# DLRM tower: five PSUM work banks, a deeper one-hot ring, staging buffers that share SBUF, row ids kept in PSUM, and a new order of gathered-row transposes, select matmuls, layer-1 chunks and evacuations

A Trainium2 kernel in raw Bass, reviewed for correctness before it was run.

## The reference

~~~python
import numpy as np
import jax
import jax.numpy as jnp
def _softmax(x, axis=-1):
    return jax.nn.softmax(x, axis=axis)
def _gelu(x):
    return jax.nn.gelu(x, approximate=True)
def _silu(x):
    return jax.nn.silu(x)
def _sigmoid(x):
    return jax.nn.sigmoid(x)
def _layernorm(x, axis=-1, eps=1e-05):
    m = jnp.mean(x, axis=axis, keepdims=True)
    v = jnp.var(x, axis=axis, keepdims=True)
    return (x - m) / jnp.sqrt(v + eps)
def _scatter_add(tgt, idx, src, axis=0):
    return tgt.at[idx].add(src)
def _segment_sum(src, seg, n):
    return jax.ops.segment_sum(src, seg, n)
kernel_name = 'mk_dlrm_tower_d1_rec_r8_9b7a50'
def setup_inputs(seed: int=0):
    np.random.seed(seed)
    _w = jnp.asarray
    def _rec_inputs():
        import jax
        import jax.numpy as jnp
        _tk = jax.random.key(seed)
        ids = jnp.stack([jax.random.randint(jax.random.fold_in(_tk, 200 + f), (2048,), 0, v, jnp.int32) for f, v in enumerate([1250, 1250, 125000, 1250, 1000, 1250, 12500, 1000, 1250, 1000, 1250, 1000, 1000, 1250, 1250, 1000, 1250, 12500, 12500, 12500, 1000, 1250, 12500, 1250, 1000, 12500, 12500])], axis=1)
        tbl_0 = 0.05 * jax.random.normal(jax.random.fold_in(_tk, 500 + 0), (1250, 128), jnp.float32)
        tbl_1 = 0.05 * jax.random.normal(jax.random.fold_in(_tk, 500 + 1), (1250, 128), jnp.float32)
        tbl_2 = 0.05 * jax.random.normal(jax.random.fold_in(_tk, 500 + 2), (125000, 128), jnp.float32)
        tbl_3 = 0.05 * jax.random.normal(jax.random.fold_in(_tk, 500 + 3), (1250, 128), jnp.float32)
        tbl_4 = 0.05 * jax.random.normal(jax.random.fold_in(_tk, 500 + 4), (1000, 128), jnp.float32)
        tbl_5 = 0.05 * jax.random.normal(jax.random.fold_in(_tk, 500 + 5), (1250, 128), jnp.float32)
        tbl_6 = 0.05 * jax.random.normal(jax.random.fold_in(_tk, 500 + 6), (12500, 128), jnp.float32)
        tbl_7 = 0.05 * jax.random.normal(jax.random.fold_in(_tk, 500 + 7), (1000, 128), jnp.float32)
        tbl_8 = 0.05 * jax.random.normal(jax.random.fold_in(_tk, 500 + 8), (1250, 128), jnp.float32)
        tbl_9 = 0.05 * jax.random.normal(jax.random.fold_in(_tk, 500 + 9), (1000, 128), jnp.float32)
        tbl_10 = 0.05 * jax.random.normal(jax.random.fold_in(_tk, 500 + 10), (1250, 128), jnp.float32)
        tbl_11 = 0.05 * jax.random.normal(jax.random.fold_in(_tk, 500 + 11), (1000, 128), jnp.float32)
        tbl_12 = 0.05 * jax.random.normal(jax.random.fold_in(_tk, 500 + 12), (1000, 128), jnp.float32)
        tbl_13 = 0.05 * jax.random.normal(jax.random.fold_in(_tk, 500 + 13), (1250, 128), jnp.float32)
        tbl_14 = 0.05 * jax.random.normal(jax.random.fold_in(_tk, 500 + 14), (1250, 128), jnp.float32)
        tbl_15 = 0.05 * jax.random.normal(jax.random.fold_in(_tk, 500 + 15), (1000, 128), jnp.float32)
        tbl_16 = 0.05 * jax.random.normal(jax.random.fold_in(_tk, 500 + 16), (1250, 128), jnp.float32)
        tbl_17 = 0.05 * jax.random.normal(jax.random.fold_in(_tk, 500 + 17), (12500, 128), jnp.float32)
        tbl_18 = 0.05 * jax.random.normal(jax.random.fold_in(_tk, 500 + 18), (12500, 128), jnp.float32)
        tbl_19 = 0.05 * jax.random.normal(jax.random.fold_in(_tk, 500 + 19), (12500, 128), jnp.float32)
        tbl_20 = 0.05 * jax.random.normal(jax.random.fold_in(_tk, 500 + 20), (1000, 128), jnp.float32)
        tbl_21 = 0.05 * jax.random.normal(jax.random.fold_in(_tk, 500 + 21), (1250, 128), jnp.float32)
        tbl_22 = 0.05 * jax.random.normal(jax.random.fold_in(_tk, 500 + 22), (12500, 128), jnp.float32)
        tbl_23 = 0.05 * jax.random.normal(jax.random.fold_in(_tk, 500 + 23), (1250, 128), jnp.float32)
        tbl_24 = 0.05 * jax.random.normal(jax.random.fold_in(_tk, 500 + 24), (1000, 128), jnp.float32)
        tbl_25 = 0.05 * jax.random.normal(jax.random.fold_in(_tk, 500 + 25), (12500, 128), jnp.float32)
        tbl_26 = 0.05 * jax.random.normal(jax.random.fold_in(_tk, 500 + 26), (12500, 128), jnp.float32)
        _rk = jax.random.fold_in(_tk, 7)
        r_bottom_mlp_out = 4.13588e-05 + 0.999923 * jax.random.normal(jax.random.fold_in(_rk, 101), (2048, 128), jnp.float32)
        W_top1 = 0.0405887 * jax.random.normal(jax.random.fold_in(_tk, 801), (607, 512), jnp.float32)
        W_top2 = 0.0441942 * jax.random.normal(jax.random.fold_in(_tk, 802), (512, 256), jnp.float32)
        W_top3 = 0.0625 * jax.random.normal(jax.random.fold_in(_tk, 803), (256, 1), jnp.float32)
        b_top1 = jnp.zeros((512,), jnp.float32)
        b_top2 = jnp.zeros((256,), jnp.float32)
        return (r_bottom_mlp_out, ids, tbl_0, tbl_1, tbl_2, tbl_3, tbl_4, tbl_5, tbl_6, tbl_7, tbl_8, tbl_9, tbl_10, tbl_11, tbl_12, tbl_13, tbl_14, tbl_15, tbl_16, tbl_17, tbl_18, tbl_19, tbl_20, tbl_21, tbl_22, tbl_23, tbl_24, tbl_25, tbl_26, W_top1, b_top1, W_top2, b_top2, W_top3)
    r_bottom_mlp_out, ids, tbl_0, tbl_1, tbl_2, tbl_3, tbl_4, tbl_5, tbl_6, tbl_7, tbl_8, tbl_9, tbl_10, tbl_11, tbl_12, tbl_13, tbl_14, tbl_15, tbl_16, tbl_17, tbl_18, tbl_19, tbl_20, tbl_21, tbl_22, tbl_23, tbl_24, tbl_25, tbl_26, W_top1, b_top1, W_top2, b_top2, W_top3 = _rec_inputs()
    def _L0_rec_setup():
        import jax, jax.numpy as jnp
        import numpy as np
        NUM_FEATURES = 27
        def _tril_indices(F):
            idx = []
            for i in range(F):
                for j in range(i):
                    idx.append(i * F + j)
            return np.asarray(idx, dtype=np.int32)
        TRIL_IDX = _tril_indices(NUM_FEATURES)
        key = jax.random.key(seed)
        k1, k2 = jax.random.split(key)
        B, F, D = (8192, NUM_FEATURES, 128)
        features = jax.random.normal(k1, (B, F, D), dtype=jnp.float32)
        bottom_mlp_out = jax.random.normal(k2, (B, D), dtype=jnp.float32)
        return {'features': features, 'bottom_mlp_out': bottom_mlp_out}
    _L0_rec_all = _L0_rec_setup()
    _L0_rec_in = {k: v for k, v in _L0_rec_all.items() if k in ()}
    del _L0_rec_all
    return {'r_bottom_mlp_out': r_bottom_mlp_out, 'ids': ids, 'tbl_0': tbl_0, 'tbl_1': tbl_1, 'tbl_2': tbl_2, 'tbl_3': tbl_3, 'tbl_4': tbl_4, 'tbl_5': tbl_5, 'tbl_6': tbl_6, 'tbl_7': tbl_7, 'tbl_8': tbl_8, 'tbl_9': tbl_9, 'tbl_10': tbl_10, 'tbl_11': tbl_11, 'tbl_12': tbl_12, 'tbl_13': tbl_13, 'tbl_14': tbl_14, 'tbl_15': tbl_15, 'tbl_16': tbl_16, 'tbl_17': tbl_17, 'tbl_18': tbl_18, 'tbl_19': tbl_19, 'tbl_20': tbl_20, 'tbl_21': tbl_21, 'tbl_22': tbl_22, 'tbl_23': tbl_23, 'tbl_24': tbl_24, 'tbl_25': tbl_25, 'tbl_26': tbl_26, 'W_top1': W_top1, 'b_top1': b_top1, 'W_top2': W_top2, 'b_top2': b_top2, 'W_top3': W_top3}
def reference(r_bottom_mlp_out, ids, tbl_0, tbl_1, tbl_2, tbl_3, tbl_4, tbl_5, tbl_6, tbl_7, tbl_8, tbl_9, tbl_10, tbl_11, tbl_12, tbl_13, tbl_14, tbl_15, tbl_16, tbl_17, tbl_18, tbl_19, tbl_20, tbl_21, tbl_22, tbl_23, tbl_24, tbl_25, tbl_26, W_top1, b_top1, W_top2, b_top2, W_top3):
    import jax
    import jax.numpy as jnp
    def _L0_rec_ref(features, bottom_mlp_out):
        import jax, jax.numpy as jnp
        import numpy as np
        NUM_FEATURES = 27
        def _tril_indices(F):
            idx = []
            for i in range(F):
                for j in range(i):
                    idx.append(i * F + j)
            return np.asarray(idx, dtype=np.int32)
        TRIL_IDX = _tril_indices(NUM_FEATURES)
        B = features.shape[0]
        F = features.shape[1]
        interactions = jnp.einsum('bfd,bgd->bfg', features, features)
        interactions = interactions.reshape(B, F * F)
        x = interactions[:, TRIL_IDX]
        return jnp.concatenate([bottom_mlp_out, x], axis=1)
    e = jnp.stack([tbl_0[ids[:, 0]], tbl_1[ids[:, 1]], tbl_2[ids[:, 2]], tbl_3[ids[:, 3]], tbl_4[ids[:, 4]], tbl_5[ids[:, 5]], tbl_6[ids[:, 6]], tbl_7[ids[:, 7]], tbl_8[ids[:, 8]], tbl_9[ids[:, 9]], tbl_10[ids[:, 10]], tbl_11[ids[:, 11]], tbl_12[ids[:, 12]], tbl_13[ids[:, 13]], tbl_14[ids[:, 14]], tbl_15[ids[:, 15]], tbl_16[ids[:, 16]], tbl_17[ids[:, 17]], tbl_18[ids[:, 18]], tbl_19[ids[:, 19]], tbl_20[ids[:, 20]], tbl_21[ids[:, 21]], tbl_22[ids[:, 22]], tbl_23[ids[:, 23]], tbl_24[ids[:, 24]], tbl_25[ids[:, 25]], tbl_26[ids[:, 26]]], axis=1)
    z = _L0_rec_ref(e, r_bottom_mlp_out)
    z = z.reshape(z.shape[0], -1)
    h = jnp.concatenate([z, r_bottom_mlp_out], axis=1)
    h = jnp.maximum(h @ W_top1 + b_top1, 0.0)
    h = jnp.maximum(h @ W_top2 + b_top2, 0.0)
    y = h @ W_top3
    return y
_drawn_inputs = setup_inputs
def setup_inputs(seed=0):
    import zlib
    import numpy as np
    out = dict(_drawn_inputs(seed))
    spreads = {'b_top1': (0.0, 0.1), 'b_top2': (0.0, 0.1)}
    factors = {'tbl_0': 4.819,
     'tbl_1': 5.021,
     'tbl_2': 4.639,
     'tbl_3': 4.193,
     'tbl_4': 4.854,
     'tbl_5': 4.245,
     'tbl_6': 4.813,
     'tbl_7': 4.144,
     'tbl_8': 4.621,
     'tbl_9': 4.993,
     'tbl_10': 4.418,
     'tbl_11': 4.547,
     'tbl_12': 4.575,
     'tbl_13': 4.317,
     'tbl_14': 4.791,
     'tbl_15': 4.975,
     'tbl_16': 4.67,
     'tbl_17': 4.959,
     'tbl_18': 4.199,
     'tbl_19': 4.349,
     'tbl_20': 4.445,
     'tbl_21': 4.916,
     'tbl_22': 4.785,
     'tbl_23': 4.954,
     'tbl_24': 4.453,
     'tbl_25': 5.05,
     'tbl_26': 4.662}
    for name, (base, spread) in spreads.items():
        noise = np.random.default_rng([zlib.crc32(name.encode()), seed]).standard_normal(out[name].shape)
        drawn = base * np.exp(spread * noise) if base else spread * noise
        out[name] = jnp.asarray(drawn.astype(out[name].dtype))
    for name, factor in factors.items():
        out[name] = (out[name] * factor).astype(out[name].dtype)
    return out
~~~

## The kernel before

This version passed the check below.

~~~python
from contextlib import ExitStack
import concourse.bass as bass
from concourse import mybir
F32 = mybir.dt.float32
F32R = mybir.dt.float32r
I32 = mybir.dt.int32
U32 = mybir.dt.uint32
ALU = mybir.AluOpType
ACT = mybir.ActivationFunctionType
P = 128
QUADS = 4
QS = P // QUADS
HALF = 2 * P
BANK = 512
BANKS = 4
SELECTED = 10
SPAN = 8
RING = 3
TILE_SLOTS = 2
STAGE = 3
def table_chunks(rows):
    chunks = -(-rows // P)
    while rows % chunks:
        chunks += 1
    return rows // chunks, chunks
def dlrm_tower(nc, bottom, ids, sel_ids, gather_tables, select_tables, w_top1, b_top1, w_top2, b_top2, w_top3, out):
    B, D = bottom.shape
    NGA, NSEL = len(gather_tables), len(select_tables)
    NF = NGA + NSEL
    HALVES = B // HALF
    TILES = 2 * HALVES
    PAIRS = NF * (NF - 1) // 2
    H1, H2 = w_top1.shape[1], w_top2.shape[1]
    M1, M2 = H1 // P, H2 // P
    QN = HALF // QUADS
    assert D == P and w_top1.shape[0] == D + PAIRS + D and NF < QS and M1 == 4 and M2 == 2
    NG = NF - 1
    PAIR_ROWS = [min(P, PAIRS - a) for a in range(0, PAIRS, P)]
    CH = len(PAIR_ROWS)
    X_ORDER = [CH] + list(reversed(range(CH)))
    X_ROWS = PAIR_ROWS + [D]
    PACKS = []
    for f in range(1, NF):
        k, g = f * (f - 1) // 2, 0
        while g < f:
            n = min(f - g, P - k % P)
            PACKS.append((f, g, n, k // P, k % P))
            k, g = k + n, g + n
    PACKS.sort(key=lambda pack: -pack[3])
    PACKS_OF = [len([pack for pack in PACKS if pack[3] == c]) for c in range(CH)]
    POOL_PACKS_OF = [len([pack for pack in PACKS[2::3] if pack[3] == c]) for c in range(CH)]
    assert CH == 3
    NGR = -(-NGA // 4)
    GROUPS = [list(range(g * NGA // NGR, (g + 1) * NGA // NGR)) for g in range(NGR)]
    shapes = sorted({t.shape[0] for t in select_tables})
    FOURS = []
    for rows in shapes:
        of_shape = [i for i in range(NSEL) if select_tables[i].shape[0] == rows]
        FOURS += [(of_shape[a:a + 4],) + table_chunks(rows) for a in range(0, len(of_shape), 4)]
    K = FOURS[0][1]
    assert all(k == K for _, k, _ in FOURS) and all(four[-1] - four[0] == len(four) - 1 for four, _, _ in FOURS)
    CHUNKS = [table_chunks(t.shape[0])[1] for t in select_tables]
    CHUNK_AT = [sum(CHUNKS[:i]) for i in range(NSEL)]
    TABLE_ORDER = [i for four, _, _ in FOURS for i in four]
    TWOS = [(four[a:a + 2], k, chunks) for four, k, chunks in FOURS for a in range(0, len(four), 2)]
    SETS = [TWOS] + [FOURS] * (HALVES - 1)
    ONEHOTS = [[(j, c) for j, (_, _, chunks) in enumerate(sets) for c in range(chunks)] for sets in SETS]
    OH_AT = [sum(len(one) for one in ONEHOTS[:h]) for h in range(HALVES + 1)]
    ROW_IDS = sorted({c for _, _, c in FOURS})
    ROW_AT = {c: sum(x for x in ROW_IDS if x < c) for c in ROW_IDS}
    GRAMS = P // QUADS // SPAN
    TWO = QUADS // 2
    SIDE = P // 2
    ROWS = SIDE + TWO * NF
    COLS = TWO * NG
    EARLY = min(NGR, len(TWOS) - 1)
    SET_START = [four[0] for four, _, _ in TWOS]
    use, fill, used, upto = {}, {}, [0] * BANKS, {}
    def take(*key):
        n = use["next"] = use.get("next", -1) + 1
        use[key] = (n % BANKS, used[n % BANKS])
        used[n % BANKS] += 1
        if key[0] != "select":
            fill[key] = len(fill) + 1
        upto[key] = list(used)
    def take_mlp(h, *layers):
        for layer in layers:
            for m in range({"mlp1": 2, "mlp2": M2, "mlp3": 1}[layer]):
                take(layer, h, m)
    for h in range(HALVES):
        for j, (four, _, _) in enumerate(SETS[h]):
            for b in range(-(-len(four) // 2)):
                take("select", h, j, b)
            if h == 0 and 0 < j <= EARLY:
                take("rows", 0, j - 1)
        for g in range(0 if h else EARLY, NGR):
            take("rows", 2 * h, g)
        if h:
            take_mlp(h - 1, "mlp1")
        take("bottom", h)
        for g in range(NGR):
            take("rows", 2 * h + 1, g)
        if h:
            take_mlp(h - 1, "mlp2", "mlp3")
    take_mlp(HALVES - 1, "mlp1", "mlp2", "mlp3")
    ids_v = ids.rearrange("(n p) f -> p n f", p=P)
    bottom_v = bottom.rearrange("(m b p) d -> m p b d", b=HALF // P, p=P)
    out_v = out.rearrange("(m s t b) one -> m t s (b one)", s=QUADS, t=2, b=QS)
    grams = nc.dram_tensor("grams", [TILES, QUADS, NF, NG, QS], F32, kind="Internal").ap()
    with ExitStack() as ctx:
        def sb(name, shape, dt=F32):
            return ctx.enter_context(nc.sbuf_tensor(name, shape, dt))
        def sem(name):
            return ctx.enter_context(nc.semaphore(name))
        ident = sb("ident", [P, P])
        row_id = sb("row_id", [P, sum(ROW_IDS)], I32)
        row_idf = sb("row_idf", [P, sum(ROW_IDS)])
        ids_all = sb("ids_all", [P, TILES, NGA], I32)
        ids_bc = sb("ids_bc", [P, NSEL, HALF], I32)
        onehot = sb("onehot", [P, RING, 4 * HALF], F32R)
        tab_hi = sb("tab_hi", [P, sum(CHUNKS), D], F32R)
        tab_lo = sb("tab_lo", [P, sum(CHUNKS), D], F32R)
        emb = sb("emb", [P, TILE_SLOTS, NGA, D])
        embT = sb("embT", [P, 2, P, NF])
        inter = sb("inter", [P, COLS, QS])
        stages = sb("stages", [P, 2 * max(CHUNKS) * D])
        packed = sb("packed", [P, CH, HALF])
        bot = sb("bot", [P, HALF // P, D])
        x_hi = sb("x_hi", [P, CH + 1, HALF], F32R)
        x_lo = sb("x_lo", [P, CH + 1, HALF], F32R)
        w1_hi = sb("w1_hi", [P, CH + 1, H1], F32R)
        w1_lo = sb("w1_lo", [P, CH + 1, H1], F32R)
        w2 = sb("w2", [P, M1, H2])
        w3 = sb("w3", [P, M2])
        b1 = sb("b1", [P, M1])
        b2 = sb("b2", [P, M2])
        h1 = sb("h1", [P, M1, HALF])
        h2 = sb("h2", [P, M2, HALF])
        y = sb("y", [1, HALF])
        longest, short = max(CHUNKS) * D, min(CHUNKS) * D
        stage = [stages[:, 0:longest], h1[:, :, :].rearrange("p m n -> p (m n)"), stages[:, longest:2 * longest]]
        assert short <= M1 * HALF and all(CHUNKS[i] * D <= short for n, i in enumerate(TABLE_ORDER) if n % STAGE == 1)
        w1_raw = [h1[:, :, :].rearrange("p m n -> p (m n)").rearrange("p (c n) -> p c n", n=H1),
                  h2[:, :, :].rearrange("p (o m) n -> p o (m n)", o=1)]
        w1_bot = [packed[:, 0:2, :].rearrange("p c n -> p (c n)"), h2[:, :, :].rearrange("p m n -> p (m n)")]
        work = ctx.enter_context(nc.psum_tensor("work", [P, BANKS, BANK], F32))
        gram = ctx.enter_context(nc.psum_tensor("gram", [P, 2, SPAN, SIDE], F32))
        ids_loaded = [sem("ids_loaded_first"), sem("ids_loaded_rest")]
        ids_bc_first = [sem(f"ids_bc_first_{j}") for j in range(len(TWOS))]
        ids_bc_loaded = sem("ids_bc_loaded")
        row_id_ready = sem("row_id_ready")
        row_idf_ready = sem("row_idf_ready")
        ident_zeroed = sem("ident_zeroed")
        ident_ready = sem("ident_ready")
        gram_zeroed = sem("gram_zeroed")
        table_staged = [sem(f"table_staged_{i}") for i in range(STAGE)]
        table_hi = sem("table_hi")
        table_lo = sem("table_lo")
        w1_bot_loaded = sem("w1_bot_loaded")
        w1_loaded = sem("w1_loaded")
        w1_bot_summed = sem("w1_bot_summed")
        w1_hi_ready = sem("w1_hi_ready")
        w1_split = sem("w1_split")
        weights_loaded = sem("weights_loaded")
        gathered = [[sem(f"gathered_{t}_{g}") for g in range(NGR)] for t in range(TILE_SLOTS)]
        onehot_ready = sem("onehot_ready")
        onehot_used = sem("onehot_used")
        filled = sem("filled")
        freed = [sem(f"freed_{b}") for b in range(BANKS)]
        grammed = sem("grammed")
        extracted = sem("extracted")
        stored = sem("stored")
        packs_loaded = [sem(f"packs_loaded_{c}") for c in range(CH)]
        packs_pool = [sem(f"packs_pool_{c}") for c in range(CH)]
        packed_hi_ready = sem("packed_hi_ready")
        packed_split = sem("packed_split")
        bot_loaded = sem("bot_loaded")
        bottom_hi_ready = sem("bottom_hi_ready")
        y_stored = sem("y_stored")
        block = ctx.enter_context(nc.Block())
        def bank(*key):
            return work[:, use[key][0], :]
        def is_filled(eng, *key):
            eng.wait_ge(filled, fill[key])
        def is_freed(eng, *key):
            eng.wait_ge(freed[use[key][0]], use[key][1] + 1)
        def freeing(*key):
            return freed[use[key][0]]
        def by_tile(*key):
            return bank(*key)[:, 0:HALF].rearrange("d (s t b) -> d t s b", s=QUADS, t=2)
        def load_packs(eng, t, packs, loaded):
            for f, g, n, c, k in packs:
                eng.dma_start(packed[k:k + n, c, t % 2 * P:(t % 2 + 1) * P].rearrange("k (s n) -> k s n", s=QUADS),
                              grams[t, :, f, g:g + n, :].rearrange("s k n -> k s n")).then_inc(loaded[c], 16)
        @block.sync
        def _(sp):
            sp.dma_start(ids_all[:, 0:2, :], ids_v[:, 0:2, :]).then_inc(ids_loaded[0], 16)
            for n, i in enumerate(TABLE_ORDER):
                if n >= STAGE:
                    sp.wait_ge(table_lo, n - STAGE + 1)
                k, chunks = table_chunks(select_tables[i].shape[0])
                for part in (slice(0, k // 16 * 16), slice(k // 16 * 16, k)):
                    sp.dma_start(stage[n % STAGE][part, 0:chunks * D],
                                 select_tables[i].rearrange("(p c) d -> p (c d)", c=chunks)[part, :]).then_inc(table_staged[n % STAGE], 16)
                if i in SET_START:
                    j = SET_START.index(i)
                    two = slice(i, i + len(TWOS[j][0]))
                    sp.dma_start(ids_bc[:, two, :], sel_ids[0][:, two, :].to_broadcast([P, len(TWOS[j][0]), HALF])).then_inc(ids_bc_first[j], 16)
                if n == 3:
                    sp.dma_start(ids_all[:, 2:, :], ids_v[:, 2:, :]).then_inc(ids_loaded[1], 16)
            sp.dma_start(bot[:, :, :], bottom_v[0]).then_inc(bot_loaded, 16)
            sp.wait_ge(w1_split, 1)
            for c, k in enumerate(PAIR_ROWS):
                sp.dma_start(w1_raw[c // 2][0:k, c % 2, :], w_top1[D + c * P:D + c * P + k, :]).then_inc(w1_loaded, 16)
            def store(t):
                sp.wait_ge(extracted, (t + 1) * GRAMS)
                for q in range(QUADS):
                    row, col = q // TWO * SIDE + q % TWO * NF, q % TWO * NG
                    sp.dma_start(grams[t, q, 1:NF, :, :], inter[row + 1:row + NF, col:col + NG, :]).then_inc(stored, 16)
                sp.wait_ge(stored, 16 * QUADS * (t + 1))
            for h in range(HALVES):
                if h + 1 < HALVES:
                    sp.wait_ge(onehot_ready, OH_AT[h + 1])
                    sp.dma_start(ids_bc[:, :, :], sel_ids[h + 1].to_broadcast([P, NSEL, HALF])).then_inc(ids_bc_loaded, 16)
                store(2 * h)
                if h:
                    sp.wait_ge(packed_split, CH * h)
                load_packs(sp, 2 * h, PACKS, packs_loaded)
                if h + 1 < HALVES:
                    is_filled(sp, "bottom", h)
                    sp.dma_start(bot[:, :, :], bottom_v[h + 1]).then_inc(bot_loaded, 16)
                store(2 * h + 1)
                load_packs(sp, 2 * h + 1, PACKS if h + 1 < HALVES else PACKS[0::3], packs_loaded)
            sp.wait_ge(y_stored, 16 * HALVES)
        @block.gpsimd
        def _(pool):
            for c in ROW_IDS:
                pool.iota(row_id[:, ROW_AT[c]:ROW_AT[c] + c], pattern=[[1, c]], base=0, channel_multiplier=c).then_inc(row_id_ready, 1)
            pool.wait_ge(ident_zeroed, 1)
            pool.affine_select(out=ident[:, :], in_=ident[:, :], compare_op=ALU.not_equal, fill=1.0,
                               base=0, pattern=[[-1, P]], channel_multiplier=1).then_inc(ident_ready, 1)
            pool.wait_ge(ids_loaded[0], 16)
            for t in range(TILES):
                if t == 2:
                    pool.wait_ge(ids_loaded[1], 16)
                for g, features in enumerate(GROUPS):
                    if t >= TILE_SLOTS:
                        is_filled(pool, "rows", t - TILE_SLOTS, g)
                    for f in features:
                        pool.indirect_dma_start(
                            out=emb[:, t % TILE_SLOTS, f, :], out_offset=None, in_=gather_tables[f],
                            in_offset=bass.IndirectOffsetOnAxis(ap=ids_all[:, t, f:f + 1].bitcast(U32), axis=0),
                        ).then_inc(gathered[t % TILE_SLOTS][g], 16)
            pool.wait_ge(packed_split, CH * (HALVES - 1))
            pool.wait_ge(stored, 16 * QUADS * TILES)
            load_packs(pool, TILES - 1, PACKS[2::3], packs_pool)
        @block.tensor
        def _(pe):
            def take_bank(*key):
                b, n = use[key]
                if n:
                    pe.wait_ge(freed[b], n)
                return work[:, b, :]
            def select(h, j):
                four, k, chunks = SETS[h][j]
                banks = [take_bank("select", h, j, b) for b in range(-(-len(four) // 2))]
                for c in range(chunks):
                    at = OH_AT[h] + ONEHOTS[h].index((j, c))
                    pe.wait_ge(onehot_ready, at + 1)
                    for i, f in enumerate(four):
                        if h == 0 and c == 0:
                            pe.wait_ge(table_lo, TABLE_ORDER.index(f) + 1)
                        out = banks[i // 2][:, i % 2 * HALF:(i % 2 + 1) * HALF]
                        for part in (tab_hi, tab_lo):
                            mm = nc.tensor.matmul(out, part[0:k, CHUNK_AT[f] + c, :], onehot[0:k, at % RING, i * HALF:(i + 1) * HALF],
                                                  start=(c == 0 and i % 2 == 0 and part is tab_hi),
                                                  stop=(c == chunks - 1 and part is tab_lo), skip_group_check=True)
                    mm.then_inc(onehot_used, 1)
            def rows(t, groups):
                for g in groups:
                    features = GROUPS[g]
                    pe.wait_ge(gathered[t % TILE_SLOTS][g], (t // TILE_SLOTS + 1) * 16 * len(features))
                    out = take_bank("rows", t, g)
                    for j, f in enumerate(features):
                        last = nc.tensor.transpose(out[:, j * P:(j + 1) * P], emb[:, t % TILE_SLOTS, f, :], ident[:, :])
                    last.then_inc(filled, 1)
            def products(t, us):
                for b, n in enumerate(upto["rows", t, NGR - 1]):
                    pe.wait_ge(freed[b], n)
                for u in us:
                    n = t * GRAMS + u
                    if n == 0:
                        pe.wait_ge(gram_zeroed, 1)
                    if n >= 2:
                        pe.wait_ge(extracted, n - 1)
                    for q in range(SPAN):
                        a = (u * SPAN + q) * QUADS
                        for side in range(2):
                            two = embT[:, t % 2, a + side * TWO:a + (side + 1) * TWO, :]
                            last = nc.tensor.matmul(gram[side * SIDE:side * SIDE + TWO * NF, n % 2, q, 0:COLS], two.rearrange("d s f -> d (s f)"),
                                                    two[:, :, 0:NG], start=True, stop=True)
                    last.then_inc(grammed, 1)
            def bottom_rows(h):
                pe.wait_ge(bot_loaded, (h + 1) * 16)
                out = take_bank("bottom", h)
                for b in range(HALF // P):
                    last = nc.tensor.transpose(out[:, b * P:(b + 1) * P], bot[:, b, :], ident[:, :])
                last.then_inc(filled, 1)
            def mlp1(h):
                if h == 0:
                    pe.wait_ge(w1_split, 3)
                blocks = [take_bank("mlp1", h, m // 2)[:, m % 2 * HALF:(m % 2 + 1) * HALF] for m in range(M1)]
                for n, c in enumerate(X_ORDER):
                    k = X_ROWS[c]
                    if c == CH:
                        is_freed(pe, "bottom", h)
                    else:
                        pe.wait_ge(packed_split, h * CH + n)
                    for m, out in enumerate(blocks):
                        cols = slice(m * P, (m + 1) * P)
                        nc.tensor.matmul(out, w1_hi[0:k, c, cols], x_hi[0:k, c, :], start=(n == 0 and m % 2 == 0), stop=False, skip_group_check=True)
                        nc.tensor.matmul(out, w1_hi[0:k, c, cols], x_lo[0:k, c, :], start=False, stop=False, skip_group_check=True)
                        last = nc.tensor.matmul(out, w1_lo[0:k, c, cols], x_hi[0:k, c, :], start=False, stop=(n == CH), skip_group_check=True)
                        if n == CH and m % 2:
                            last.then_inc(filled, 1)
            def mlp2(h):
                if h == 0:
                    pe.wait_ge(weights_loaded, 16 * 4)
                for m in range(M2):
                    out = take_bank("mlp2", h, m)[:, 0:HALF]
                    for c in range(M1):
                        if m == 0:
                            is_freed(pe, "mlp1", h, c // 2)
                        last = nc.tensor.matmul(out, w2[:, c, m * P:(m + 1) * P], h1[:, c, :], start=(c == 0), stop=(c == M1 - 1))
                    last.then_inc(filled, 1)
            def mlp3(h):
                out = take_bank("mlp3", h, 0)[0:1, 0:HALF]
                for c in range(M2):
                    is_freed(pe, "mlp2", h, c)
                    last = nc.tensor.matmul(out, w3[:, c:c + 1], h2[:, c, :], start=(c == 0), stop=(c == M2 - 1))
                last.then_inc(filled, 1)
            pe.wait_ge(ident_ready, 1)
            for h in range(HALVES):
                for j in range(len(SETS[h])):
                    select(h, j)
                    if h == 0 and 0 < j <= EARLY:
                        rows(0, [j - 1])
                rows(2 * h, range(0 if h else EARLY, NGR))
                products(2 * h, range(GRAMS))
                if h:
                    mlp1(h - 1)
                bottom_rows(h)
                rows(2 * h + 1, range(NGR))
                if h:
                    mlp2(h - 1)
                products(2 * h + 1, range(2))
                if h:
                    mlp3(h - 1)
                products(2 * h + 1, range(2, GRAMS))
            mlp1(HALVES - 1)
            mlp2(HALVES - 1)
            mlp3(HALVES - 1)
        def rows_out(eng, copy, t, g):
            f, k = GROUPS[g][0], len(GROUPS[g])
            is_filled(eng, "rows", t, g)
            copy(embT[:, t % 2, :, f:f + k],
                 bank("rows", t, g)[:, 0:k * P].rearrange("d (f n) -> d n f", n=P)).then_inc(freeing("rows", t, g), 1)
        @block.vector
        def _(dve):
            dve.memset(ident[:, :], 0.0).then_inc(ident_zeroed, 1)
            dve.memset(gram[P // QUADS:SIDE, :, :, :], 0.0).then_inc(gram_zeroed, 1)
            dve.wait_ge(row_id_ready, len(ROW_IDS))
            nc.vector.tensor_copy(row_idf[:, :], row_id[:, :]).then_inc(row_idf_ready, 1)
            dve.wait_ge(row_idf_ready, 1)
            def split_table(n):
                i = TABLE_ORDER[n]
                rows = slice(CHUNK_AT[i], CHUNK_AT[i] + CHUNKS[i])
                dve.wait_ge(table_hi, n + 1)
                nc.vector.tensor_tensor(tab_lo[0:K, rows, :].rearrange("p c d -> p (c d)"), stage[n % STAGE][0:K, 0:CHUNKS[i] * D],
                                        tab_hi[0:K, rows, :].rearrange("p c d -> p (c d)").bitcast(F32), ALU.subtract).then_inc(table_lo, 1)
            def one_hot(h, n):
                j, c = ONEHOTS[h][n]
                four, k, chunks = SETS[h][j]
                at = OH_AT[h] + n
                if h == 0 and c == 0:
                    dve.wait_ge(ids_bc_first[j], 16)
                elif n == 0:
                    dve.wait_ge(ids_bc_loaded, 16 * h)
                if at >= RING:
                    dve.wait_ge(onehot_used, at - RING + 1)
                nc.vector.tensor_scalar(onehot[0:k, at % RING, 0:len(four) * HALF],
                                        ids_bc[0:k, four[0]:four[-1] + 1, :].rearrange("p i n -> p (i n)"),
                                        row_idf[0:k, ROW_AT[chunks] + c:ROW_AT[chunks] + c + 1], None, ALU.is_equal).then_inc(onehot_ready, 1)
            def split_w1_bottom():
                dve.wait_ge(w1_bot_loaded, 32)
                nc.vector.tensor_tensor(w1_bot[0], w1_bot[0], w1_bot[1], ALU.add).then_inc(w1_bot_summed, 1)
                dve.wait_ge(w1_bot_summed, 1)
                nc.vector.tensor_copy(w1_hi[:, CH, :], w1_bot[0]).then_inc(w1_hi_ready, 1)
                dve.wait_ge(w1_hi_ready, 1)
                nc.vector.tensor_tensor(w1_lo[:, CH, :], w1_bot[0], w1_hi[:, CH, :].bitcast(F32), ALU.subtract).then_inc(w1_split, 1)
            def split_w1():
                dve.wait_ge(w1_loaded, 16 * CH)
                parts = [(PAIR_ROWS[1], slice(0, 2), w1_raw[0]), (PAIR_ROWS[2], slice(2, 3), w1_raw[1])]
                for k, cs, raw in parts:
                    nc.vector.tensor_copy(w1_hi[0:k, cs, :], raw[0:k, :, :]).then_inc(w1_hi_ready, 1)
                for n, (k, cs, raw) in enumerate(parts):
                    dve.wait_ge(w1_hi_ready, n + 2)
                    nc.vector.tensor_tensor(w1_lo[0:k, cs, :], raw[0:k, :, :], w1_hi[0:k, cs, :].bitcast(F32), ALU.subtract).then_inc(w1_split, 1)
            def split_packed(h):
                for n, c in enumerate(X_ORDER[1:]):
                    k = X_ROWS[c]
                    dve.wait_ge(packed_hi_ready, h * CH + n + 1)
                    nc.vector.tensor_tensor(x_lo[0:k, c, :], packed[0:k, c, :], x_hi[0:k, c, :].bitcast(F32), ALU.subtract).then_inc(packed_split, 1)
            def split_bottom(h):
                dve.wait_ge(bottom_hi_ready, h + 1)
                nc.vector.tensor_tensor(x_lo[:, CH, :].rearrange("d (t s b) -> d t s b", t=2, s=QUADS), by_tile("bottom", h),
                                        x_hi[:, CH, :].bitcast(F32).rearrange("d (t s b) -> d t s b", t=2, s=QUADS), ALU.subtract).then_inc(freeing("bottom", h), 1)
            tables = 0
            for h in range(HALVES):
                for n, (j, c) in enumerate(ONEHOTS[h]):
                    if h == 0 and c == 0:
                        for _ in TWOS[j][0]:
                            split_table(tables)
                            tables += 1
                    one_hot(h, n)
                if h:
                    for g in range(1, NGR, 2):
                        rows_out(dve, nc.vector.tensor_copy, 2 * h, g)
                if h:
                    split_packed(h - 1)
                else:
                    split_w1_bottom()
                    split_w1()
                split_bottom(h)
                for g in range(1, NGR, 2):
                    rows_out(dve, nc.vector.tensor_copy, 2 * h + 1, g)
            split_packed(HALVES - 1)
        @block.scalar
        def _(act):
            def round_tables(j):
                for i in TWOS[j][0]:
                    n, rows = TABLE_ORDER.index(i), slice(CHUNK_AT[i], CHUNK_AT[i] + CHUNKS[i])
                    act.wait_ge(table_staged[n % STAGE], 32 * (n // STAGE + 1))
                    nc.scalar.copy(tab_hi[0:K, rows, :].rearrange("p c d -> p (c d)"), stage[n % STAGE][0:K, 0:CHUNKS[i] * D]).then_inc(table_hi, 1)
            def load_weights():
                act.dma_start(w1_bot[0], w_top1[0:D, :]).then_inc(w1_bot_loaded, 16)
                act.dma_start(w1_bot[1], w_top1[D + PAIRS:, :]).then_inc(w1_bot_loaded, 16)
                act.dma_start(w2[:, :, :], w_top2.rearrange("(c p) n -> p c n", p=P)).then_inc(weights_loaded, 16)
                with nc.allow_non_contiguous_dma(reason="a few hundred elements"):
                    act.dma_start(w3[:, :], w_top3.rearrange("(c p) one -> p (c one)", p=P)).then_inc(weights_loaded, 16)
                    act.dma_start(b1[:, :], b_top1.rearrange("(c p) -> p c", p=P)).then_inc(weights_loaded, 16)
                    act.dma_start(b2[:, :], b_top2.rearrange("(c p) -> p c", p=P)).then_inc(weights_loaded, 16)
            def select_out(h, j):
                four, k, chunks = SETS[h][j]
                act.wait_ge(onehot_used, OH_AT[h] + max(x for x, one in enumerate(ONEHOTS[h]) if one[0] == j) + 1)
                for b in range(-(-len(four) // 2)):
                    two = four[2 * b:2 * b + 2]
                    f, n = NGA + two[0], len(two)
                    nc.scalar.copy(embT[:, :, :, f:f + n], bank("select", h, j, b)[:, 0:n * HALF].rearrange("d (f i p) -> d i p f", f=n, p=P)
                                   ).then_inc(freeing("select", h, j, b), 1)
            def extract(t, u):
                n = t * GRAMS + u
                act.wait_ge(grammed, n + 1)
                if t:
                    act.wait_ge(stored, 16 * QUADS * t)
                nc.scalar.copy(inter[0:ROWS, :, u * SPAN:(u + 1) * SPAN],
                               gram[0:ROWS, n % 2, :, 0:COLS].rearrange("f q g -> f g q")).then_inc(extracted, 1)
            def round_packed(h):
                if h:
                    is_filled(act, "mlp1", h - 1, 1)
                for c in X_ORDER[1:]:
                    k = X_ROWS[c]
                    by_pool = POOL_PACKS_OF[c] if h + 1 == HALVES else 0
                    act.wait_ge(packs_loaded[c], 16 * (2 * PACKS_OF[c] * (h + 1) - by_pool))
                    if by_pool:
                        act.wait_ge(packs_pool[c], 16 * by_pool)
                    nc.scalar.copy(x_hi[0:k, c, :], packed[0:k, c, :]).then_inc(packed_hi_ready, 1)
            def round_bottom(h):
                is_filled(act, "bottom", h)
                nc.scalar.copy(x_hi[:, CH, :].rearrange("d (t s b) -> d t s b", t=2, s=QUADS), by_tile("bottom", h)).then_inc(bottom_hi_ready, 1)
            def relu1(h):
                if h == 0:
                    act.wait_ge(weights_loaded, 16 * 4)
                for m in range(M1):
                    if m % 2 == 0:
                        is_filled(act, "mlp1", h, m // 2)
                    last = nc.scalar.activation(h1[:, m, :], bank("mlp1", h, m // 2)[:, m % 2 * HALF:(m % 2 + 1) * HALF], ACT.Relu, bias=b1[:, m:m + 1])
                    if m % 2:
                        last.then_inc(freeing("mlp1", h, m // 2), 1)
            def relu2(h):
                for m in range(M2):
                    is_filled(act, "mlp2", h, m)
                    nc.scalar.activation(h2[:, m, :], bank("mlp2", h, m)[:, 0:HALF], ACT.Relu, bias=b2[:, m:m + 1]).then_inc(freeing("mlp2", h, m), 1)
            def result(h):
                is_filled(act, "mlp3", h, 0)
                if h:
                    act.wait_ge(y_stored, 16 * h)
                nc.scalar.copy(y[:, :], bank("mlp3", h, 0)[0:1, 0:HALF]).then_inc(freeing("mlp3", h, 0), 1)
                is_freed(act, "mlp3", h, 0)
                act.dma_start(out_v[h], y[:, :].rearrange("o (t s b) -> o t s b", t=2, s=QUADS)).then_inc(y_stored, 16)
            for h in range(HALVES):
                if h:
                    act.wait_ge(grammed, 2 * h * GRAMS)
                if h == 0:
                    round_tables(0)
                    round_tables(1)
                for j in range(len(SETS[h])):
                    select_out(h, j)
                    if h == 0:
                        if j + 2 < len(TWOS):
                            round_tables(j + 2)
                        elif j + 2 == len(TWOS):
                            load_weights()
                        if 0 < j <= EARLY:
                            rows_out(act, nc.scalar.copy, 0, j - 1)
                for g in range(0, NGR, 2) if h else range(EARLY, NGR):
                    rows_out(act, nc.scalar.copy, 2 * h, g)
                extract(2 * h, 0)
                if h:
                    round_packed(h - 1)
                for u in range(1, GRAMS):
                    extract(2 * h, u)
                if h:
                    relu1(h - 1)
                round_bottom(h)
                for g in range(0, NGR, 2):
                    rows_out(act, nc.scalar.copy, 2 * h + 1, g)
                if h:
                    relu2(h - 1)
                for u in range(GRAMS):
                    extract(2 * h + 1, u)
                    if h and u == 1:
                        result(h - 1)
            last = HALVES - 1
            act.wait_ge(packed_split, CH * last)
            act.wait_ge(stored, 16 * QUADS * TILES)
            load_packs(act, TILES - 1, PACKS[1::3], packs_loaded)
            round_packed(last)
            relu1(last)
            relu2(last)
            result(last)
NF = 27
D = 128
def kernel(**inputs):
    import numpy as _np
    import concourse.bacc as _bacc
    from concourse import mybir as _mybir
    from concourse.bass_utils import run_bass_kernel_spmd as _run
    nc = _bacc.Bacc("TRN2", target_bir_lowering=False, num_devices=1)
    arrays = {}
    def take(name, a):
        a = _np.ascontiguousarray(a)
        arrays[f"in_{name}"] = a
        return nc.dram_tensor(f"in_{name}", a.shape, _mybir.dt.from_np(a.dtype), kind="ExternalInput").ap()
    by_rows = sorted(range(NF), key=lambda f: (inputs[f"tbl_{f}"].shape[0], f))
    selected = sorted(by_rows[:SELECTED])
    gathered = sorted(by_rows[SELECTED:])
    order = gathered + selected
    w = _np.asarray(inputs["W_top1"])
    pairs = [(max(order[f], order[g]), min(order[f], order[g])) for f in range(NF) for g in range(f)]
    at = [D + a * (a - 1) // 2 + b for a, b in pairs]
    w = _np.concatenate([w[:D], w[_np.array(at)], w[D + len(at):]])
    ids = _np.asarray(inputs["ids"])
    ids = ids.reshape(-1, QUADS, HALF // P, QS, NF).transpose(0, 2, 3, 1, 4).reshape(ids.shape)
    sel_ids = ids[:, selected].reshape(-1, HALF, SELECTED).transpose(0, 2, 1)
    sel_ids = _np.concatenate([sel_ids, _np.zeros_like(sel_ids[:1])])[:, None]
    args = [take("bottom", inputs["r_bottom_mlp_out"]), take("ids", ids[:, gathered]), take("sel_ids", sel_ids),
            [take(f"tbl_{f}", inputs[f"tbl_{f}"]) for f in gathered],
            [take(f"tbl_{f}", inputs[f"tbl_{f}"]) for f in selected], take("W_top1", w)]
    args += [take(n, inputs[n]) for n in ("b_top1", "W_top2", "b_top2", "W_top3")]
    out = nc.dram_tensor("out_0", (ids.shape[0], 1), F32, kind="ExternalOutput").ap()
    dlrm_tower(nc, *args, out)
    r = _run(nc, [arrays], core_ids=[0])
    return r.results[0]["out_0"]
~~~

## The change

The change aims to keep TensorE busier in each half. The gathered-row transposes move in among the select matmuls, so ScalarE evacuates them while later selects run, and the bottom chunk of layer 1 is issued ahead of the Gram products. A fifth work bank and a five-deep one-hot ring give this order slack. SBUF is paid for by staging tables in `inter` and in a shared `misc` buffer that later holds `packed`, `bot` and `y`. The one-hot compare becomes a `tensor_tensor` against row ids in PSUM, so that it stays out of the two-port mode that locks GpSimd out.

~~~diff
--- before.py
+++ after.py
@@ -11,12 +11,12 @@
 QUADS = 4
 QS = P // QUADS
 HALF = 2 * P
 BANK = 512
-BANKS = 4
+BANKS = 5
 SELECTED = 10
 SPAN = 8
-RING = 3
+RING = 5
 TILE_SLOTS = 2
 STAGE = 3
 def table_chunks(rows):
     chunks = -(-rows // P)
@@ -72,9 +72,13 @@
     TWO = QUADS // 2
     SIDE = P // 2
     ROWS = SIDE + TWO * NF
     COLS = TWO * NG
-    EARLY = min(NGR, len(TWOS) - 1)
+    def rows_behind(h, j):
+        if h:
+            return range(NGR) if j == max(0, len(FOURS) - 2) else range(0)
+        return range(j - 1, NGR if j == len(TWOS) - 1 else j) if 0 < j <= NGR else range(0)
+    assert len(TWOS) - 1 <= NGR
     SET_START = [four[0] for four, _, _ in TWOS]
     use, fill, used, upto = {}, {}, [0] * BANKS, {}
     def take(*key):
         n = use["next"] = use.get("next", -1) + 1
@@ -90,12 +94,10 @@
     for h in range(HALVES):
         for j, (four, _, _) in enumerate(SETS[h]):
             for b in range(-(-len(four) // 2)):
                 take("select", h, j, b)
-            if h == 0 and 0 < j <= EARLY:
-                take("rows", 0, j - 1)
-        for g in range(0 if h else EARLY, NGR):
-            take("rows", 2 * h, g)
+            for g in rows_behind(h, j):
+                take("rows", 2 * h, g)
         if h:
             take_mlp(h - 1, "mlp1")
         take("bottom", h)
         for g in range(NGR):
@@ -113,20 +115,17 @@
         def sem(name):
             return ctx.enter_context(nc.semaphore(name))
         ident = sb("ident", [P, P])
         row_id = sb("row_id", [P, sum(ROW_IDS)], I32)
-        row_idf = sb("row_idf", [P, sum(ROW_IDS)])
         ids_all = sb("ids_all", [P, TILES, NGA], I32)
         ids_bc = sb("ids_bc", [P, NSEL, HALF], I32)
         onehot = sb("onehot", [P, RING, 4 * HALF], F32R)
         tab_hi = sb("tab_hi", [P, sum(CHUNKS), D], F32R)
         tab_lo = sb("tab_lo", [P, sum(CHUNKS), D], F32R)
         emb = sb("emb", [P, TILE_SLOTS, NGA, D])
         embT = sb("embT", [P, 2, P, NF])
         inter = sb("inter", [P, COLS, QS])
-        stages = sb("stages", [P, 2 * max(CHUNKS) * D])
-        packed = sb("packed", [P, CH, HALF])
-        bot = sb("bot", [P, HALF // P, D])
+        misc = sb("misc", [P, (CH + 2) * HALF])
         x_hi = sb("x_hi", [P, CH + 1, HALF], F32R)
         x_lo = sb("x_lo", [P, CH + 1, HALF], F32R)
         w1_hi = sb("w1_hi", [P, CH + 1, H1], F32R)
         w1_lo = sb("w1_lo", [P, CH + 1, H1], F32R)
@@ -135,16 +134,20 @@
         b1 = sb("b1", [P, M1])
         b2 = sb("b2", [P, M2])
         h1 = sb("h1", [P, M1, HALF])
         h2 = sb("h2", [P, M2, HALF])
-        y = sb("y", [1, HALF])
+        packed = misc[:, 0:CH * HALF].rearrange("p (c n) -> p c n", c=CH)
+        bot = misc[:, CH * HALF:(CH + 1) * HALF].rearrange("p (b d) -> p b d", d=D)
+        y = misc[0:1, (CH + 1) * HALF:]
         longest, short = max(CHUNKS) * D, min(CHUNKS) * D
-        stage = [stages[:, 0:longest], h1[:, :, :].rearrange("p m n -> p (m n)"), stages[:, longest:2 * longest]]
+        stage = [inter[:, :, :].rearrange("p c n -> p (c n)"), h1[:, :, :].rearrange("p m n -> p (m n)"), misc]
+        assert longest <= COLS * QS and longest <= (CH + 2) * HALF and D * (HALF // P) == HALF
         assert short <= M1 * HALF and all(CHUNKS[i] * D <= short for n, i in enumerate(TABLE_ORDER) if n % STAGE == 1)
         w1_raw = [h1[:, :, :].rearrange("p m n -> p (m n)").rearrange("p (c n) -> p c n", n=H1),
                   h2[:, :, :].rearrange("p (o m) n -> p o (m n)", o=1)]
         w1_bot = [packed[:, 0:2, :].rearrange("p c n -> p (c n)"), h2[:, :, :].rearrange("p m n -> p (m n)")]
         work = ctx.enter_context(nc.psum_tensor("work", [P, BANKS, BANK], F32))
+        row_idf = ctx.enter_context(nc.psum_tensor("row_idf", [P, sum(ROW_IDS)], F32))
         gram = ctx.enter_context(nc.psum_tensor("gram", [P, 2, SPAN, SIDE], F32))
         ids_loaded = [sem("ids_loaded_first"), sem("ids_loaded_rest")]
         ids_bc_first = [sem(f"ids_bc_first_{j}") for j in range(len(TWOS))]
         ids_bc_loaded = sem("ids_bc_loaded")
@@ -207,8 +210,9 @@
                     two = slice(i, i + len(TWOS[j][0]))
                     sp.dma_start(ids_bc[:, two, :], sel_ids[0][:, two, :].to_broadcast([P, len(TWOS[j][0]), HALF])).then_inc(ids_bc_first[j], 16)
                 if n == 3:
                     sp.dma_start(ids_all[:, 2:, :], ids_v[:, 2:, :]).then_inc(ids_loaded[1], 16)
+            sp.wait_ge(table_lo, NSEL)
             sp.dma_start(bot[:, :, :], bottom_v[0]).then_inc(bot_loaded, 16)
             sp.wait_ge(w1_split, 1)
             for c, k in enumerate(PAIR_ROWS):
                 sp.dma_start(w1_raw[c // 2][0:k, c % 2, :], w_top1[D + c * P:D + c * P + k, :]).then_inc(w1_loaded, 16)
@@ -305,14 +309,17 @@
                 out = take_bank("bottom", h)
                 for b in range(HALF // P):
                     last = nc.tensor.transpose(out[:, b * P:(b + 1) * P], bot[:, b, :], ident[:, :])
                 last.then_inc(filled, 1)
-            def mlp1(h):
+            def mlp1(h, chunks):
                 if h == 0:
                     pe.wait_ge(w1_split, 3)
-                blocks = [take_bank("mlp1", h, m // 2)[:, m % 2 * HALF:(m % 2 + 1) * HALF] for m in range(M1)]
-                for n, c in enumerate(X_ORDER):
-                    k = X_ROWS[c]
+                if X_ORDER[0] in chunks:
+                    for b in range(2):
+                        take_bank("mlp1", h, b)
+                blocks = [bank("mlp1", h, m // 2)[:, m % 2 * HALF:(m % 2 + 1) * HALF] for m in range(M1)]
+                for c in chunks:
+                    k, n = X_ROWS[c], X_ORDER.index(c)
                     if c == CH:
                         is_freed(pe, "bottom", h)
                     else:
                         pe.wait_ge(packed_split, h * CH + n)
@@ -342,23 +349,23 @@
             pe.wait_ge(ident_ready, 1)
             for h in range(HALVES):
                 for j in range(len(SETS[h])):
                     select(h, j)
-                    if h == 0 and 0 < j <= EARLY:
-                        rows(0, [j - 1])
-                rows(2 * h, range(0 if h else EARLY, NGR))
+                    rows(2 * h, rows_behind(h, j))
+                if h:
+                    mlp1(h - 1, X_ORDER[:1])
                 products(2 * h, range(GRAMS))
                 if h:
-                    mlp1(h - 1)
+                    mlp1(h - 1, X_ORDER[1:])
                 bottom_rows(h)
                 rows(2 * h + 1, range(NGR))
                 if h:
                     mlp2(h - 1)
                 products(2 * h + 1, range(2))
                 if h:
                     mlp3(h - 1)
                 products(2 * h + 1, range(2, GRAMS))
-            mlp1(HALVES - 1)
+            mlp1(HALVES - 1, X_ORDER)
             mlp2(HALVES - 1)
             mlp3(HALVES - 1)
         def rows_out(eng, copy, t, g):
             f, k = GROUPS[g][0], len(GROUPS[g])
@@ -387,11 +394,12 @@
                 elif n == 0:
                     dve.wait_ge(ids_bc_loaded, 16 * h)
                 if at >= RING:
                     dve.wait_ge(onehot_used, at - RING + 1)
-                nc.vector.tensor_scalar(onehot[0:k, at % RING, 0:len(four) * HALF],
+                width = len(four) * HALF
+                nc.vector.tensor_tensor(onehot[0:k, at % RING, 0:width],
                                         ids_bc[0:k, four[0]:four[-1] + 1, :].rearrange("p i n -> p (i n)"),
-                                        row_idf[0:k, ROW_AT[chunks] + c:ROW_AT[chunks] + c + 1], None, ALU.is_equal).then_inc(onehot_ready, 1)
+                                        row_idf[0:k, ROW_AT[chunks] + c:ROW_AT[chunks] + c + 1].to_broadcast([k, width]), ALU.is_equal).then_inc(onehot_ready, 1)
             def split_w1_bottom():
                 dve.wait_ge(w1_bot_loaded, 32)
                 nc.vector.tensor_tensor(w1_bot[0], w1_bot[0], w1_bot[1], ALU.add).then_inc(w1_bot_summed, 1)
                 dve.wait_ge(w1_bot_summed, 1)
@@ -423,11 +431,8 @@
                             split_table(tables)
                             tables += 1
                     one_hot(h, n)
                 if h:
-                    for g in range(1, NGR, 2):
-                        rows_out(dve, nc.vector.tensor_copy, 2 * h, g)
-                if h:
                     split_packed(h - 1)
                 else:
                     split_w1_bottom()
                     split_w1()
@@ -442,8 +447,9 @@
                     n, rows = TABLE_ORDER.index(i), slice(CHUNK_AT[i], CHUNK_AT[i] + CHUNKS[i])
                     act.wait_ge(table_staged[n % STAGE], 32 * (n // STAGE + 1))
                     nc.scalar.copy(tab_hi[0:K, rows, :].rearrange("p c d -> p (c d)"), stage[n % STAGE][0:K, 0:CHUNKS[i] * D]).then_inc(table_hi, 1)
             def load_weights():
+                act.wait_ge(table_lo, NSEL)
                 act.dma_start(w1_bot[0], w_top1[0:D, :]).then_inc(w1_bot_loaded, 16)
                 act.dma_start(w1_bot[1], w_top1[D + PAIRS:, :]).then_inc(w1_bot_loaded, 16)
                 act.dma_start(w2[:, :, :], w_top2.rearrange("(c p) n -> p c n", p=P)).then_inc(weights_loaded, 16)
                 with nc.allow_non_contiguous_dma(reason="a few hundred elements"):
@@ -510,17 +516,14 @@
                         if j + 2 < len(TWOS):
                             round_tables(j + 2)
                         elif j + 2 == len(TWOS):
                             load_weights()
-                        if 0 < j <= EARLY:
-                            rows_out(act, nc.scalar.copy, 0, j - 1)
-                for g in range(0, NGR, 2) if h else range(EARLY, NGR):
-                    rows_out(act, nc.scalar.copy, 2 * h, g)
-                extract(2 * h, 0)
+                    for g in rows_behind(h, j):
+                        rows_out(act, nc.scalar.copy, 2 * h, g)
+                for u in range(GRAMS):
+                    extract(2 * h, u)
                 if h:
                     round_packed(h - 1)
-                for u in range(1, GRAMS):
-                    extract(2 * h, u)
                 if h:
                     relu1(h - 1)
                 round_bottom(h)
                 for g in range(0, NGR, 2):
~~~

## The check

The check is the build for the chip, then a run in the instruction-level simulator with its race detector on. The run must end, and the outputs must be finite and agree with the reference within bounds. The ways it can end:

A. it passes
B. a data race: two accesses to the same memory (SBUF, PSUM or DRAM) that nothing orders, a PSUM bank conflict among them
C. a semaphore race: a wait that different increments can meet, or an increment or clear that is not ordered with a wait and can change what the wait sees
D. deadlock or hang: instructions wait on each other for ever, whether the build finds the cycle, the simulator stops, or the run times out
E. NaN or inf turns up in an output or on the way
F. wrong values: finite, but they differ from the reference by more than the check allows
G. a read of memory that was never written or still holds another tile's data, or an access out of bounds
H. the build refuses the kernel: no space, an operand or instruction that the hardware rules do not allow, or a check of the builder such as low-precision accumulation
I. the chip stops the program with an error

## The review, before the run

Sizes: 17 gathered and 10 selected features, `HALVES` = 8, `NGR` = 5, `GRAMS` = 4. `TWOS` has 5 entries and `FOURS` has 3, the last being the two 1250-row tables.

**embT, the highest risk.** ScalarE writes it in `select_out` and `rows_out`, VectorE in some `rows_out`, and PE reads every feature in `products`. The guard in `products` is `for b, n in enumerate(upto["rows", t, NGR - 1]): pe.wait_ge(freed[b], n)`. It covers only banks taken up to the last row group of that tile. Before the change the row groups came after all selects, so the guard covered the selects too.

Now `rows_behind(h, j)` for h > 0 returns `range(NGR)` at j = 1, so select j = 2 is taken after the rows. Counting takes:
- h = 0 uses takes 0 to 15.
- In h = 1, select 0 takes 16 and 17, select 1 takes 18 and 19, and rows(2, 0..4) take 20 to 24.
- Select(1, 2) is take 25, on bank 0. mlp1(0) is takes 26 and 27, on banks 1 and 2.

At rows(2, 4), `used` is [5, 5, 5, 5, 5]. Select(1, 2) raises `freed[0]` to 6, and `products(2)` waits only for 5.

Other waits that might close this:
- `take_bank("mlp1", 0, 0)` and `take_bank("mlp1", 0, 1)` wait for `freed[1]` and `freed[2]` ≥ 5, which are rows groups 1 and 2.
- `is_freed(pe, "bottom", h)` concerns the previous half.
- In `products`, `extracted` ≥ n - 1 asks for 7 at n = 8 and 8 at n = 9. Both were reached in tile 1. Only u = 2 asks for 9, which follows `select_out(1, 2)` in ScalarE's order.

So for u = 0 and 1 nothing orders PE's read of `two`, which spans all 27 features, after ScalarE's write of `embT[:, :, :, f:f + n]` for features 17 and 18. ScalarE does rows_out 0 to 4 and then `select_out(h, 2)`, while PE is released by the rows_out alone. The same hole recurs at every even tile with h > 0. Without a detector it would show as stale embeddings. h = 0 is safe because groups 3 and 4 follow select 4, and odd tiles are safe because their rows come after everything.

**Staging aliases.** Safe. `inter` holds tables 0, 3, 6 and 9. `extract(0, 0)` follows ScalarE's own `act.wait_ge(table_lo, NSEL)` in `load_weights`. `misc` holds tables 2, 5 and 8. The `bot` load follows `sp.wait_ge(table_lo, NSEL)`, `w1_bot` follows the ScalarE wait, and `packed` follows `w1_split`. 1280 floats fit both buffers.

**Deadlock from the new waits.** None found. Before `load_weights`, ScalarE has issued all five `round_tables`, select_out 0 to 3 and rows_out 0 and 1. VectorE reaches split 9 once `onehot_used` is 27, inside select 3, whose bank 0 is already free.

**filled order.** The take order matches PE's issue order. mlp1 increments `filled` only at `n == CH`, in its second part.

**mlp1 split.** `n` comes from `X_ORDER.index(c)`, so `start` occurs once per bank. The products between the two parts use only the gram banks.

**One-hot.** The int32 and fp32 inputs compare exactly at these id sizes. One input is in PSUM and one in SBUF, which VectorE permits. `row_idf` is fully written and waited on through `row_idf_ready`. The ring waits use `RING`.

**Space.** SBUF comes to about 210,100 bytes per partition against about 212,800, less than before. PSUM is 5 + 1 + 2 banks if `row_idf` gets its own bank. A packed allocation would misalign `gram`, which is the remaining build risk.

**Least trusted:** the `upto["rows", t, NGR - 1]` guard in `products` for even tiles after the first half.

A 4%, B 86%, C 1%, D 1%, E 0.5%, F 3%, G 1%, H 3%, I 0.5%.

Forecast: B.

## The result

The version failed with a data race.

~~~text
RaceCondition: Single-core race (core 0)
WRITE(embT) without proper synchronization with prior op READ(embT) which is PE instruction #530, but this WRITE is only synchronized with PE instructions through #517.
Prior Instruction I-2240 :  PE Matmult wait:S[extracted]>=7 out=[dt.float32@gram_set:[[1024, 54], [1, 52]]] in=[dt.float32@embT_set:[[6912, 128], [27, 2], [1, 26]], dt.float32@embT_set:[[6912, 128], [1, 54]]] start_tensor_calc=True stop_tensor_calc=True tile_size=(128, 64) tile_position=(0, 0) 
Current Instruction I-6121 : ACT TensorCopy wait:S[onehot_used]>=68 out=[dt.float32@embT_set+17:[[6912, 128], [27, 256], [1, 2]]] in=[dt.float32@work_set:[[2560, 128], [1, 256], [256, 2]]]  update:S[freed_0]++1
~~~

## The repair

A later version passed the same check. Against the failing version:

~~~diff
--- before.py
+++ after.py
@@ -86,7 +86,6 @@
         used[n % BANKS] += 1
         if key[0] != "select":
             fill[key] = len(fill) + 1
-        upto[key] = list(used)
     def take_mlp(h, *layers):
         for layer in layers:
             for m in range({"mlp1": 2, "mlp2": M2, "mlp3": 1}[layer]):
@@ -97,11 +96,13 @@
                 take("select", h, j, b)
             for g in rows_behind(h, j):
                 take("rows", 2 * h, g)
+        upto["gram", 2 * h] = list(used)
         if h:
             take_mlp(h - 1, "mlp1")
         take("bottom", h)
         for g in range(NGR):
             take("rows", 2 * h + 1, g)
+        upto["gram", 2 * h + 1] = list(used)
         if h:
             take_mlp(h - 1, "mlp2", "mlp3")
     take_mlp(HALVES - 1, "mlp1", "mlp2", "mlp3")
@@ -289,7 +290,7 @@
                         last = nc.tensor.transpose(out[:, j * P:(j + 1) * P], emb[:, t % TILE_SLOTS, f, :], ident[:, :])
                     last.then_inc(filled, 1)
             def products(t, us):
-                for b, n in enumerate(upto["rows", t, NGR - 1]):
+                for b, n in enumerate(upto["gram", t]):
                     pe.wait_ge(freed[b], n)
                 for u in us:
                     n = t * GRAMS + u
~~~

## Which parts matter

Each of these was run through the same check:

- only the part of the repair at lines 100 to 100 (from `if h:`) of the failing version: failed with a data race, as before
- only the part of the repair at lines 105 to 105 (from `if h:`) of the failing version: failed with a data race, as before
- the repair without its part at lines 89 to 89 (from `upto[key] = list(used)`) of the failing version: passed the check

## Why

The race is on `embT`, between PE's Gram matmuls and ScalarE's evacuation of the last select of a half. PE's guard on that data is in `products`: `for b, n in enumerate(upto["rows", t, NGR - 1]): pe.wait_ge(freed[b], n)`. The snapshot in `upto` counts bank takes up to the last row group of the tile. That covers every writer only while the last row group is taken after all selects.

The change broke this order for h > 0. `FOURS` has three entries, so `return range(NGR) if j == max(0, len(FOURS) - 2) else range(0)` puts all five row groups behind select 1, and select 2 comes after them. In half 1 the takes run:
- selects 0 and 1 are takes 16 to 19;
- rows(2, 0..4) are takes 20 to 24, which leaves `used` at [5, 5, 5, 5, 5];
- select(1, 2) is take 25, the sixth on bank 0.

So `products(2)` waits for `freed[0]` ≥ 5, while the copy out of select(1, 2) is what raises it to 6.

The message matches by count.
- **The write.** `OH_AT[1]` is 42 and half 1 has 26 one-hots, so `onehot_used` >= 68 is `select_out(1, 2)`. It updates `freed_0` and writes `embT_set+17`, two features wide, over both tile slots.
- **The read.** PE issues 332 matmuls and transposes in half 0 (168 + 17 + 64 + 2 + 17 + 64). In half 1 it issues 64 + 64 + 17 + 40 up to the end of select(1, 2), which makes 517. Twelve matmuls of `mlp1(h - 1, X_ORDER[:1])` follow, so #530 is the first Gram matmul of tile 2. Its `extracted` >= 7 is n = 8.

The write therefore knows PE only through #517, and nothing makes #530 wait for the write. The report names the read, which spans features 17 and 18, as the prior operation and ScalarE's write as the current one.

The repair takes the snapshot after the whole select and row loop, with `upto["gram", 2 * h] = list(used)`, and `products` uses `upto["gram", t]`. For tile 2 it holds [6, 5, 5, 5, 5], so PE waits for the increment that `select_out(1, 2)` itself makes. That is a real ordering, so it is a cure. The snapshot stands before `take_mlp(h - 1, "mlp1")`. By the code, one taken after it would make PE wait for `relu1`, which ScalarE runs only after the extracts of those same products (not run).

The parts:
- The even-tile line alone, and the odd-tile line alone, still failed with the race, because `products` still read the old key.
- The odd-tile snapshot holds the same values as the old `upto["rows", 2 * h + 1, NGR - 1]`. It is needed because the lookup key changed for both tiles.
- Leaving `upto[key] = list(used)` in place passed, so removing it is cleanup.

The new lookup line on its own was not run. The smallest set the evidence supports is the two snapshots with the lookup, which is the run that kept line 89.

Two things are not settled. No output of the failing version is shown, so whether its values were wrong, and by how much, is unknown. That the later halves race too follows from the same order in the code; the message shows only half 1.

## On a chip

It can do harm: PE can multiply the previous half's embeddings of features 17 and 18 and give wrong Gram products, and nothing in the kernel would report it. This rests on the code, where no semaphore makes the Gram matmuls of u = 0 and 1 wait for that write, and on the Trainium skill, "Trainium Architecture — The Big Picture", which says that engines run in parallel and that unsynchronised access to the same memory is a real hazard; no run on a chip is shown.

## The review in hindsight

The review chose B and named the failing place. The deciding step was to number the bank takes under the new order instead of trusting the unchanged guard: "At rows(2, 4), `used` is [5, 5, 5, 5, 5]. Select(1, 2) raises `freed[0]` to 6, and `products(2)` waits only for 5."

It then tried the other waits that could have closed the hole: the two `take_bank("mlp1", ...)` waits, the wait on "bottom", and `extracted`. It found that the wait of u = 2 is the first that is ordered behind `select_out(1, 2)`. The reported matmul is the first of u = 0, inside the window it gave, and the two features are the ones it named.

One sentence is loose: "Before the change the row groups came after all selects". In half 0 of the earlier kernel the first three groups were already taken between selects, and groups 3 and 4 followed every select. The guard needs the last group to do so, so the conclusion stands.

Its remaining build risk, the placement of `gram` beside `row_idf` in PSUM, did not come about: the build went through and the run reached the race detector.

## What to carry to other kernels

When a wait count is a snapshot taken at a named event, such as the last row group, any reordering of the work needs a check that this event is still the last writer of what the wait protects. Number the takes per bank in the new order and compare the value waited for with the value the last producer reaches. Do this for the steady-state trips as well as the first: here half 0 kept the old order and was safe, while half 1 was not.
